# Pacing of the GpSimd row gathers in the layer-3 attention block

A Trainium2 kernel in raw Bass, reviewed for correctness before it was run.

## The reference

~~~python
import numpy as np
import jax
import jax.numpy as jnp
def _softmax(x, axis=-1):
    return jax.nn.softmax(x, axis=axis)
def _gelu(x):
    return jax.nn.gelu(x, approximate=True)
def _silu(x):
    return jax.nn.silu(x)
def _sigmoid(x):
    return jax.nn.sigmoid(x)
def _layernorm(x, axis=-1, eps=1e-05):
    m = jnp.mean(x, axis=axis, keepdims=True)
    v = jnp.var(x, axis=axis, keepdims=True)
    return (x - m) / jnp.sqrt(v + eps)
def _scatter_add(tgt, idx, src, axis=0):
    return tgt.at[idx].add(src)
def _segment_sum(src, seg, n):
    return jax.ops.segment_sum(src, seg, n)
kernel_name = 'mk_gnn_preln_d4_gnn_r16_9c8155'
def setup_inputs(seed: int=0):
    np.random.seed(seed)
    _w = jnp.asarray
    def _rec_inputs():
        import jax
        import jax.numpy as jnp
        _gk = jax.random.key(seed)
        x = -0.0005121 + 1.001 * jax.random.normal(jax.random.fold_in(_gk, 1), (3125, 64), jnp.float32)
        src = jax.random.randint(jax.random.fold_in(_gk, 2), (100000,), 0, 3125, jnp.int32)
        dst = jax.random.randint(jax.random.fold_in(_gk, 3), (100000,), 0, 3125, jnp.int32)
        _o = jnp.argsort(dst, stable=True)
        src = src[_o]
        dst = dst[_o]
        edge_attr_64 = -8.16379e-05 + 0.999858 * jax.random.normal(jax.random.fold_in(_gk, 12), (100000, 64), jnp.float32)
        return (x, src, dst, edge_attr_64)
    x, src, dst, edge_attr_64 = _rec_inputs()
    def _L0_gnn_setup():
        import jax, jax.numpy as jnp
        import numpy as np
        NEG_SLOPE = 0.2
        def _gat_forward(atom_features, edges, W, a, merge_kernel):
            N = atom_features.shape[0]
            U = W.shape[-1]
            src, dst = (edges[:, 0], edges[:, 1])
            h = jnp.einsum('nf,hfu->nhu', atom_features, W)
            a_src = a[:, :U, 0]
            a_dst = a[:, U:, 0]
            alpha_src = jnp.einsum('nhu,hu->nh', h, a_src)
            alpha_dst = jnp.einsum('nhu,hu->nh', h, a_dst)
            scores = jax.nn.leaky_relu(alpha_src[src] + alpha_dst[dst], NEG_SLOPE)
            att = jnp.exp(jnp.clip(scores, -2.0, 2.0))
            att_sum = jax.ops.segment_sum(att, src, num_segments=N)
            att_norm = att / att_sum[src]
            msgs = h[dst] * att_norm[:, :, None]
            out = jax.ops.segment_sum(msgs, src, num_segments=N)
            merged = out.reshape(N, -1)
            return jax.nn.leaky_relu(merged @ merge_kernel, NEG_SLOPE)
        key = jax.random.key(seed)
        ks = jax.random.split(key, 6)
        N, E, F, U, H = (3125, 50000, 64, 64, 8)
        atom_features = jax.random.normal(ks[0], (N, F), dtype=jnp.float32)
        src = jnp.sort(jax.random.randint(ks[1], (E,), 0, N, dtype=jnp.int32))
        dst = jax.random.randint(ks[2], (E,), 0, N, dtype=jnp.int32)
        edges = jnp.stack([src, dst], axis=1)
        W = jax.random.normal(ks[3], (H, F, U), dtype=jnp.float32) * 0.1
        a = jax.random.normal(ks[4], (H, 2 * U, 1), dtype=jnp.float32) * 0.1
        merge_kernel = jax.random.normal(ks[5], (H * U, U), dtype=jnp.float32) * 0.05
        return {'atom_features': atom_features, 'edges': edges, 'W': W, 'a': a, 'merge_kernel': merge_kernel}
    _L0_gnn_all = _L0_gnn_setup()
    _L0_gnn_in = {k: v for k, v in _L0_gnn_all.items() if k in ('W', 'a', 'merge_kernel')}
    del _L0_gnn_all
    def _L1_gnn_setup():
        import jax, jax.numpy as jnp
        import numpy as np
        N_NODES = 6250
        N_EDGES = 78125
        D_IN = 64
        D_HID = 64
        D_OUT = 64
        def sage_conv(x, edge_index, w_l, b_l, w_r):
            src, dst = (edge_index[0], edge_index[1])
            n = x.shape[0]
            msg_sum = jax.ops.segment_sum(x[src], dst, num_segments=n)
            deg = jax.ops.segment_sum(jnp.ones((src.shape[0],), x.dtype), dst, num_segments=n)
            mean = msg_sum / jnp.maximum(deg, 1.0)[:, None]
            return mean @ w_l + b_l + x @ w_r
        key = jax.random.key(seed)
        ks = jax.random.split(key, 8)
        x = jax.random.normal(ks[0], (N_NODES, D_IN), dtype=jnp.float32)
        edge_index = jax.random.randint(ks[1], (2, N_EDGES), 0, N_NODES, dtype=jnp.int64)
        s1 = 1.0 / np.sqrt(D_IN)
        s2 = 1.0 / np.sqrt(D_HID)
        w1_l = jax.random.uniform(ks[2], (D_IN, D_HID), jnp.float32, -s1, s1)
        w1_r = jax.random.uniform(ks[3], (D_IN, D_HID), jnp.float32, -s1, s1)
        b1 = jax.random.uniform(ks[4], (D_HID,), jnp.float32, -s1, s1)
        w2_l = jax.random.uniform(ks[5], (D_HID, D_OUT), jnp.float32, -s2, s2)
        w2_r = jax.random.uniform(ks[6], (D_HID, D_OUT), jnp.float32, -s2, s2)
        b2 = jax.random.uniform(ks[7], (D_OUT,), jnp.float32, -s2, s2)
        return {'x': x, 'edge_index': edge_index, 'w1_l': w1_l, 'b1': b1, 'w1_r': w1_r, 'w2_l': w2_l, 'b2': b2, 'w2_r': w2_r}
    _L1_gnn_all = _L1_gnn_setup()
    _L1_gnn_in = {k: v for k, v in _L1_gnn_all.items() if k in ('w1_l', 'b1', 'w1_r', 'w2_l', 'b2', 'w2_r')}
    del _L1_gnn_all
    def _L2_gnn_setup():
        import jax, jax.numpy as jnp
        import numpy as np
        N_NODES = 6250
        N_EDGES = 100000
        D_IN = 64
        D_OUT = 64
        key = jax.random.key(seed)
        k_h, k_e, k_src, k_dst, k_w = jax.random.split(key, 5)
        h = jax.random.normal(k_h, (N_NODES, D_IN), dtype=jnp.float32)
        e = jax.random.normal(k_e, (N_EDGES, D_IN), dtype=jnp.float32)
        src = jax.random.randint(k_src, (N_EDGES,), 0, N_NODES, dtype=jnp.int32)
        dst = jax.random.randint(k_dst, (N_EDGES,), 0, N_NODES, dtype=jnp.int32)
        W = jax.random.normal(k_w, (D_OUT, 2 * D_IN), dtype=jnp.float32) * (1.0 / np.sqrt(2 * D_IN))
        b = jnp.zeros((D_OUT,), dtype=jnp.float32)
        return {'h': h, 'e': e, 'src': src, 'dst': dst, 'W': W, 'b': b}
    _L2_gnn_all = _L2_gnn_setup()
    _L2_gnn_in = {k: v for k, v in _L2_gnn_all.items() if k in ('W', 'b')}
    del _L2_gnn_all
    def _L3_gnn_setup():
        import jax, jax.numpy as jnp
        import numpy as np
        N, E, D, H = (3125, 31250, 64, 8)
        LN_EPS = 1e-05
        SM_EPS = 1e-16
        SLOPE = 0.2
        def layer_norm(x, g, b):
            mu = jnp.mean(x, axis=-1, keepdims=True)
            var = jnp.mean((x - mu) ** 2, axis=-1, keepdims=True)
            return (x - mu) * jax.lax.rsqrt(var + LN_EPS) * g + b
        key = jax.random.key(seed)
        ks = jax.random.split(key, 12)
        glorot = lambda k, shape: jax.random.normal(k, shape, jnp.float32) * np.sqrt(2.0 / (shape[0] + shape[-1]))
        return {'x': jax.random.normal(ks[0], (N, D), jnp.float32), 'edge_index': jax.random.randint(ks[1], (2, E), 0, N, jnp.int64), 'W_att': glorot(ks[2], (D, H * D)), 'att_src': glorot(ks[3], (H, D)), 'att_dst': glorot(ks[4], (H, D)), 'bias_att': jnp.zeros((D,), jnp.float32), 'W1': glorot(ks[5], (D, 2 * D)), 'b1': jnp.zeros((2 * D,), jnp.float32), 'W2': glorot(ks[6], (2 * D, D)), 'b2': jnp.zeros((D,), jnp.float32), 'ln1_g': jnp.ones((D,), jnp.float32), 'ln1_b': jnp.zeros((D,), jnp.float32), 'ln2_g': jnp.ones((D,), jnp.float32), 'ln2_b': jnp.zeros((D,), jnp.float32)}
    _L3_gnn_all = _L3_gnn_setup()
    _L3_gnn_in = {k: v for k, v in _L3_gnn_all.items() if k in ('W_att', 'att_src', 'att_dst', 'bias_att', 'W1', 'b1', 'W2', 'b2', 'ln1_g', 'ln1_b', 'ln2_g', 'ln2_b')}
    del _L3_gnn_all
    return {'x': x, 'src': src, 'dst': dst, 'edge_attr_64': edge_attr_64, 'L0_gnn_W': _L0_gnn_in['W'], 'L0_gnn_a': _L0_gnn_in['a'], 'L0_gnn_merge_kernel': _L0_gnn_in['merge_kernel'], 'L1_gnn_w1_l': _L1_gnn_in['w1_l'], 'L1_gnn_b1': _L1_gnn_in['b1'], 'L1_gnn_w1_r': _L1_gnn_in['w1_r'], 'L1_gnn_w2_l': _L1_gnn_in['w2_l'], 'L1_gnn_b2': _L1_gnn_in['b2'], 'L1_gnn_w2_r': _L1_gnn_in['w2_r'], 'L2_gnn_W': _L2_gnn_in['W'], 'L2_gnn_b': _L2_gnn_in['b'], 'L3_gnn_W_att': _L3_gnn_in['W_att'], 'L3_gnn_att_src': _L3_gnn_in['att_src'], 'L3_gnn_att_dst': _L3_gnn_in['att_dst'], 'L3_gnn_bias_att': _L3_gnn_in['bias_att'], 'L3_gnn_W1': _L3_gnn_in['W1'], 'L3_gnn_b1': _L3_gnn_in['b1'], 'L3_gnn_W2': _L3_gnn_in['W2'], 'L3_gnn_b2': _L3_gnn_in['b2'], 'L3_gnn_ln1_g': _L3_gnn_in['ln1_g'], 'L3_gnn_ln1_b': _L3_gnn_in['ln1_b'], 'L3_gnn_ln2_g': _L3_gnn_in['ln2_g'], 'L3_gnn_ln2_b': _L3_gnn_in['ln2_b']}
def reference(x, src, dst, edge_attr_64, L0_gnn_W, L0_gnn_a, L0_gnn_merge_kernel, L1_gnn_w1_l, L1_gnn_b1, L1_gnn_w1_r, L1_gnn_w2_l, L1_gnn_b2, L1_gnn_w2_r, L2_gnn_W, L2_gnn_b, L3_gnn_W_att, L3_gnn_att_src, L3_gnn_att_dst, L3_gnn_bias_att, L3_gnn_W1, L3_gnn_b1, L3_gnn_W2, L3_gnn_b2, L3_gnn_ln1_g, L3_gnn_ln1_b, L3_gnn_ln2_g, L3_gnn_ln2_b):
    import jax
    import jax.numpy as jnp
    def _L0_gnn_ref(atom_features, edges, W, a, merge_kernel):
        import jax, jax.numpy as jnp
        import numpy as np
        NEG_SLOPE = 0.2
        def _gat_forward(atom_features, edges, W, a, merge_kernel):
            N = atom_features.shape[0]
            U = W.shape[-1]
            src, dst = (edges[:, 0], edges[:, 1])
            h = jnp.einsum('nf,hfu->nhu', atom_features, W)
            a_src = a[:, :U, 0]
            a_dst = a[:, U:, 0]
            alpha_src = jnp.einsum('nhu,hu->nh', h, a_src)
            alpha_dst = jnp.einsum('nhu,hu->nh', h, a_dst)
            scores = jax.nn.leaky_relu(alpha_src[src] + alpha_dst[dst], NEG_SLOPE)
            att = jnp.exp(jnp.clip(scores, -2.0, 2.0))
            att_sum = jax.ops.segment_sum(att, src, num_segments=N)
            att_norm = att / att_sum[src]
            msgs = h[dst] * att_norm[:, :, None]
            out = jax.ops.segment_sum(msgs, src, num_segments=N)
            merged = out.reshape(N, -1)
            return jax.nn.leaky_relu(merged @ merge_kernel, NEG_SLOPE)
        return _gat_forward(atom_features, edges, W, a, merge_kernel)
    def _L1_gnn_ref(x, edge_index, w1_l, b1, w1_r, w2_l, b2, w2_r):
        import jax, jax.numpy as jnp
        import numpy as np
        N_NODES = 6250
        N_EDGES = 78125
        D_IN = 64
        D_HID = 64
        D_OUT = 64
        def sage_conv(x, edge_index, w_l, b_l, w_r):
            src, dst = (edge_index[0], edge_index[1])
            n = x.shape[0]
            msg_sum = jax.ops.segment_sum(x[src], dst, num_segments=n)
            deg = jax.ops.segment_sum(jnp.ones((src.shape[0],), x.dtype), dst, num_segments=n)
            mean = msg_sum / jnp.maximum(deg, 1.0)[:, None]
            return mean @ w_l + b_l + x @ w_r
        h = jax.nn.relu(sage_conv(x, edge_index, w1_l, b1, w1_r))
        return sage_conv(h, edge_index, w2_l, b2, w2_r)
    def _L2_gnn_ref(h, e, src, dst, W, b):
        import jax, jax.numpy as jnp
        import numpy as np
        N_NODES = 6250
        N_EDGES = 100000
        D_IN = 64
        D_OUT = 64
        n_nodes = h.shape[0]
        msg = h[src] * e
        summed = jax.ops.segment_sum(msg, dst, num_segments=n_nodes)
        cnt = jax.ops.segment_sum(jnp.ones((msg.shape[0],), msg.dtype), dst, num_segments=n_nodes)
        h_N = summed / jnp.maximum(cnt, 1.0)[:, None]
        h_total = jnp.concatenate([h, h_N], axis=1)
        return h_total @ W.T + b
    def _L3_gnn_ref(x, edge_index, W_att, att_src, att_dst, bias_att, W1, b1, W2, b2, ln1_g, ln1_b, ln2_g, ln2_b):
        import jax, jax.numpy as jnp
        import numpy as np
        N, E, D, H = (3125, 31250, 64, 8)
        LN_EPS = 1e-05
        SM_EPS = 1e-16
        SLOPE = 0.2
        def layer_norm(x, g, b):
            mu = jnp.mean(x, axis=-1, keepdims=True)
            var = jnp.mean((x - mu) ** 2, axis=-1, keepdims=True)
            return (x - mu) * jax.lax.rsqrt(var + LN_EPS) * g + b
        n = x.shape[0]
        h = (x @ W_att).reshape(n, H, D)
        a_src = jnp.einsum('nhc,hc->nh', h, att_src)
        a_dst = jnp.einsum('nhc,hc->nh', h, att_dst)
        loops = jnp.arange(n, dtype=edge_index.dtype)
        src = jnp.concatenate([edge_index[0], loops])
        dst = jnp.concatenate([edge_index[1], loops])
        e = a_src[src] + a_dst[dst]
        e = jnp.where(e > 0, e, SLOPE * e)
        m = jax.ops.segment_max(e, dst, num_segments=n)
        e = jnp.exp(e - m[dst])
        s = jax.ops.segment_sum(e, dst, num_segments=n)
        alpha = e / (s[dst] + SM_EPS)
        msg = alpha[:, :, None] * h[src]
        out = jax.ops.segment_sum(msg, dst, num_segments=n)
        att_out = out.mean(axis=1) + bias_att
        x1 = layer_norm(att_out + x, ln1_g, ln1_b)
        ff = jax.nn.relu(x1 @ W1 + b1) @ W2 + b2
        return layer_norm(ff + x1, ln2_g, ln2_b)
    edge_index = jnp.stack([src, dst])
    edge_index_t = jnp.stack([src, dst], axis=1)
    h = jnp.maximum(_layernorm(x, axis=-1), 0.0)
    x = x + _L0_gnn_ref(h, edge_index_t, L0_gnn_W, L0_gnn_a, L0_gnn_merge_kernel)
    h = jnp.maximum(_layernorm(x, axis=-1), 0.0)
    x = x + _L1_gnn_ref(h, edge_index, L1_gnn_w1_l, L1_gnn_b1, L1_gnn_w1_r, L1_gnn_w2_l, L1_gnn_b2, L1_gnn_w2_r)
    h = jnp.maximum(_layernorm(x, axis=-1), 0.0)
    x = x + _L2_gnn_ref(h, edge_attr_64, src, dst, L2_gnn_W, L2_gnn_b)
    h = jnp.maximum(_layernorm(x, axis=-1), 0.0)
    x = x + _L3_gnn_ref(h, edge_index, L3_gnn_W_att, L3_gnn_att_src, L3_gnn_att_dst, L3_gnn_bias_att, L3_gnn_W1, L3_gnn_b1, L3_gnn_W2, L3_gnn_b2, L3_gnn_ln1_g, L3_gnn_ln1_b, L3_gnn_ln2_g, L3_gnn_ln2_b)
    return x
_drawn_inputs = setup_inputs
def setup_inputs(seed=0):
    import zlib
    import numpy as np
    out = dict(_drawn_inputs(seed))
    spreads = {'L2_gnn_b': (0.0, 0.1),
     'L3_gnn_bias_att': (0.0, 0.1),
     'L3_gnn_b1': (0.0, 0.1),
     'L3_gnn_b2': (0.0, 0.1),
     'L3_gnn_ln1_g': (1.0, 0.2),
     'L3_gnn_ln1_b': (0.0, 0.1),
     'L3_gnn_ln2_g': (1.0, 0.2),
     'L3_gnn_ln2_b': (0.0, 0.1)}
    factors = {'L3_gnn_att_src': 8.0, 'L3_gnn_att_dst': 8.0}
    for name, (base, spread) in spreads.items():
        noise = np.random.default_rng([zlib.crc32(name.encode()), seed]).standard_normal(out[name].shape)
        drawn = base * np.exp(spread * noise) if base else spread * noise
        out[name] = jnp.asarray(drawn.astype(out[name].dtype))
    for name, factor in factors.items():
        out[name] = (out[name] * factor).astype(out[name].dtype)
    return out
~~~

## The kernel before

This version passed the check below.

Parts that the change does not touch are left out, as marked.

~~~python
import math
from contextlib import ExitStack
import concourse.bass as bass
from concourse import mybir
from concourse.bass import OrderedEngineSet
F32 = mybir.dt.float32
BF16 = mybir.dt.bfloat16
F16 = mybir.dt.float16
I32 = mybir.dt.int32
ALU = mybir.AluOpType
ACT = mybir.ActivationFunctionType
AX = mybir.AxisListType
N, E, F, H = 3125, 100000, 64, 8
P = 125
W = N // P
T = 4
U = 8
G = E // (P * T)
ROWS = 100
EACH = E // ROWS
HALVES = EACH // (P * T)
HF = H * F
D = 25
V = N // D
KV = G + V - 1
UV = 12
CW = 26 * D
FAR = 1.0e30
AT_ONCE = 2
HELD = 4
EARLY = 2
EXTRA = 2
WIDE = 112
BATCH = 16
DEEP = 6
TILE = 128
TILES = (E + TILE - 1) // TILE
LAST = E - (TILES - 1) * TILE
TB = (TILES + TILE - 1) // TILE
RING = 12
HOTS = 8
IN_ACC = 8
REST = 2
PACK = 16
BLK = 128
J = 16
NW = W * BLK // J
STEPS3 = TILES + NW - 1
KJ = -(-STEPS3 // PACK) * PACK
STEPS = 4
GROUP = 4
AHEAD = 16
HERE = 16
WEIGHTS = 4
AT_LOAD = 4
SCORED, JOINED, SETTLED = 4, 7, 10
BLOCKS = [(0, 7), (7, 6), (13, 6), (19, 6)]
WIDEST = 7
PAIR = 2
IN_BANK = 4
ZS = 6
RAWS = 4
LOWEST = math.exp(-4.0)
PART = 64
NP = -(-TILES // PART)
RING3 = 320
R3 = F + 1 + H
E_PAD = TILES * TILE
STEPS2 = TILES + W - 1
KT = -(-STEPS2 // PACK) * PACK
class Own:
    def __init__(self, eng, sem):
        self.eng, self.sem, self.n = eng, sem, 0
    def __call__(self, instruction):
        self.n += 1
        instruction.then_inc(self.sem, 1)
        self.eng.wait_ge(self.sem, self.n)
def rounds(nc, eng, step, load, steps, u):
    last = steps // u - 1
    def one_round(q):
        if load:
            values = load(q)
            for j in range(u):
                step(q, j, values[j])
        else:
            for j in range(u):
                step(q, j)
    one_round(0)
    with nc.Fori(1, last, 1, engines=OrderedEngineSet([eng.engine]), hint_back_edge=True) as q:
        one_round(q)
    one_round(last)
def early(q, j, n):
    return isinstance(q, int) and q == 0 and j < n
def over(ap, shape):
    return ap.to_broadcast(list(shape))
class SharedSems:
    def __init__(self, nc, stack, n):
        self.nc, self.used = nc, 0
        self.all = [stack.enter_context(nc.semaphore(f"shared{i}")) for i in range(n)]
        assert [x.num for x in self.all] == list(range(self.all[0].num, self.all[0].num + n))
    def reset(self):
        if self.used:
            first = self.all[0].num
            self.nc.all_engine_barrier(sems_to_clear=range(first, first + self.used))
        self.used = 0
    def take(self):
        self.used += 1
        return self.all[self.used - 1]
class Scope:
    def __init__(self, nc, stack, tag, shared=None):
        self.nc, self.stack, self.tag, self.shared = nc, stack, tag, shared
        if shared:
            shared.reset()
    def sb(self, name, shape, dt=F32):
        return self.stack.enter_context(self.nc.sbuf_tensor(f"{self.tag}_{name}", shape, dt))
    def ps(self, name, shape=(128, 512)):
        return self.stack.enter_context(self.nc.psum_tensor(f"{self.tag}_{name}", list(shape), F32))
    def sem(self, name):
        return self.shared.take()
    def sems(self, name, n):
        return [self.sem(f"{name}{i}") for i in range(n)]
    def pool_dma_sems(self, name, n):
        return [self.stack.enter_context(self.nc.semaphore(f"{self.tag}_{name}{i}")) for i in range(n)]
def keep_windows(v, windows, table):
    each = table.shape[1]
    for i in range(4):
        last = v.tensor_copy(table[32 * i:32 * i + 1, :], windows[32 * i:32 * i + 1, i * each:(i + 1) * each])
    return last
class Unpack:
    def __init__(self, nc, engine, kind, words, count):
        self.nc, self.engine, self.kind, self.words, self.count, self.last = nc, engine, kind, words, count, -1
    def window(self, k):
        assert k == self.last + 1
        self.last = k
        each = self.words.shape[1]
        row, i = 32 * (k // each), k % each
        if i % AT_LOAD == 0:
            _, self.values = self.nc.values_load_multi_w_load_instructions(
                self.words[row:row + 1, i:i + AT_LOAD], engines=[self.kind], min_val=0, max_val=self.count - 1,
                skip_runtime_bounds_check_because="the table holds windows, which are under count")
        return self.values[i % AT_LOAD]
    def place(self, k, window, ring):
        low, high = max(0, k - self.count + 1) // ring, min(k, TILES - 1) // ring
        if low == high:
            place = window * -1 + (k - low * ring)
        else:
            past = self.engine.snap(window * -1 + (k - high * ring))
            place = past + (past < 0) * ring
        return self.engine.snap(place).with_bounds(min_val=0, max_val=ring - 1)
def norm_scratch(s):
    s.mean, s.var, s.root = s.sb("mean", [P, W]), s.sb("var", [P, W]), s.sb("root", [P, W])
    s.cen, s.sq = s.sb("cen", [P, W, F]), s.sb("sq", [P, W, F])
    s.var_ready, s.root_ready, s.norms = s.sem("var_ready"), s.sem("root_ready"), 0
def layer_norm(nc, own, s, x, y, relu=True):
    v = nc.vector
    own(v.tensor_reduce(s.mean[:, :], x, AX.X, ALU.add))
    own(v.tensor_scalar(s.mean[:, :], s.mean[:, :], 1.0 / F, None, ALU.mult))
    own(v.tensor_tensor(s.cen[:, :, :], x, over(s.mean[:, :].unsqueeze(2), (P, W, F)), ALU.subtract))
# ... lines 159 to 174 left out
def set_up(nc, m, io):
    with ExitStack() as stack:
# ... lines 177 to 196 left out
        @block.gpsimd
        def _(pool):
            own = Own(pool, made)
            g = nc.gpsimd
            own(g.memset(m.ident[:, :], 0.0))
# ... lines 202 to 479 left out
def attend(nc, m, tag):
    blocks = [(p, w0, n) for p in range(0, H, PAIR) for w0, n in BLOCKS]
    steps = [(b, w) for b in range(len(blocks)) for w in range(W)]
    with ExitStack() as stack:
# ... lines 484 to 512 left out
        def _(sp):
# ... lines 514 to 531 left out
            for k, (b, w) in enumerate(steps):
                load_raw(k)
                if w == RAWS and b + 1 < len(blocks):
                    load_near(b + 1)
        @block.gpsimd
        def _(pool):
            g = nc.gpsimd
            g.memset(value[:, :, :], 0.0).then_inc(blank, 1)
            pool.wait_ge(blank, 1)
            g.memset(value[F:F + 1, :, F:F + 1], 1.0).then_inc(blank, 1)
            pool.wait_ge(blank, 2)
            def gather(b):
                p, w0, n = blocks[b]
                here = m.gathered[:, w0:w0 + n, :]
                pool.wait_ge(shared, b + 1)
                if p == 0:
                    g.tensor_tensor(here, share[:, 0, 0:n, :], share[:, 1, 0:n, :], ALU.add).then_inc(gathered, 1)
                    return
                g.tensor_tensor(here, here, share[:, 0, 0:n, :], ALU.add).then_inc(kept, 1)
                pool.wait_ge(kept, b - len(BLOCKS) + 1)
                g.tensor_tensor(here, here, share[:, 1, 0:n, :], ALU.add).then_inc(gathered, 1)
            for k, (b, w) in enumerate(steps):
                pool.wait_ge(raw_in[k % RAWS], 32 * (k // RAWS + 1))
                if k >= 2:
                    pool.wait_ge(count_ready, k - 1)
                n = count(k)
                g.tensor_copy(laid[k % 2][:, 0:n * P].rearrange("p (b v d) -> p b v d", b=n, d=D),
                              raw[k % RAWS][:, 0:n * P].rearrange("p (v b d) -> p b v d", b=n, d=D)).then_inc(laid_out, 1)
                if b and w == 5:
                    gather(b - 1)
            gather(len(blocks) - 1)
        @block.vector
        def _(dve):
# ... lines 565 to 603 left out
            for k, (b, w) in enumerate(steps):
                weigh(k)
                if k + 3 < len(steps):
                    add(k + 3)
                if b and w == 4:
                    divide(b - 1)
            divide(len(blocks) - 1)
        @block.scalar
        def _(act):
# ... lines 613 to 638 left out
            for k, (b, w) in enumerate(steps):
                if k + 1 < len(steps):
                    bend(k + 1)
                rise(k)
                if b and w == 0:
                    evict(b - 1)
            evict(len(blocks) - 1)
        @block.tensor
        def _(pe):
# ... lines 648 to 660 left out
            def add_up(k):
                b, w = steps[k]
                n = PAIR * count(k)
                pe.wait_ge(weighed, k + 1)
                if w == 0 and b:
                    pe.wait_ge(evicted, b)
                for c in range(-(-n // IN_BANK)):
# ... lines 668 to 686 left out
            for k, (b, w) in enumerate(steps):
                if k + 1 < len(steps):
                    turn_counts(k + 1)
                add_up(k)
                if b and w == 2:
                    heads(b - 1)
            heads(len(blocks) - 1)
class Counts:
    def __init__(self, nc, stack, m):
# ... lines 696 to 712 left out
        self.counts_in = [stack.enter_context(nc.semaphore(f"counts_in{i}")) for i in range(HELD + EXTRA)]
    def grow(self, nc, stack):
        each = AT_ONCE * V // W * CW
        extra = [stack.enter_context(nc.sbuf_tensor(f"counts_extra{i}", [128, each], F32)) for i in range(EXTRA)]
# ... lines 717 to 729 left out
def count_sum(nc, m, tag, turn_no, with_tiles=False):
# ... lines 731 to 733 left out
    with ExitStack() as stack:
# ... lines 735 to 743 left out
        if tiles:
            @block.gpsimd
            def _(pool):
                tiles.gpsimd(pool)
        @block.sync
        def _(sp):
            room = held.room(turn_no)
            for c, x in enumerate(order):
                if c == HELD and tiles:
                    tiles.sp(sp)
                if c >= room:
                    sp.wait_ge(sums_ready, c - room + 1)
                if x in held.loads and (c >= EARLY if turn_no == 0 else c >= room - 1):
                    held.load(sp, x)
        @block.vector
        def _(dve):
            nc.vector.memset(h_one[:, :, F:F + 1], 1.0)
            nc.vector.tensor_copy(h_one[:, :, 0:F], m.h[:, :, :]).then_inc(h_ready, 1)
            for c, (w, n) in enumerate(chunks):
                if c == 2 and tiles:
                    tiles.find_finish(dve)
                if c == 4 and tiles:
                    tiles.select(dve)
                if c == 6 and tiles:
                    tiles.relate(dve)
                dve.wait_ge(turned, c + 1)
# ... lines 770 to 779 left out
        def _(pe):
# ... lines 781 to 790 left out
            for c, x in enumerate(order):
# ... lines 792 to 801 left out
                if c:
                    turn(c - 1)
                if tiles and c == 3:
                    tiles.count_finished(pe)
                if tiles and c == 5:
                    tiles.pick_keys(pe)
            turn(len(chunks) - 1)
class Tiles:
# ... lines 810 to 822 left out
    def used(self, b):
        return min(TILE, TILES - TILE * b)
    def gpsimd(self, pool):
        g = self.nc.gpsimd
        g.memset(self.src_i[:, :, :], 0).then_inc(self.cleared, 1)
# ... lines 828 to 899 left out
def tile_sum(nc, m, tag, edge_attr):
    rounds_n, batches = -(-STEPS2 // U), (TILES + U - 1) // U
    with ExitStack() as stack:
# ... lines 903 to 936 left out
        @block.gpsimd
        def _(pool):
            nc.gpsimd.memset(zeros[:, :], 0.0).then_inc(zeroed, 1)
            windows3.gpsimd(pool)
            for b in range(batches):
                if b >= RING:
                    pool.wait_ge(sums_ready, finished(b))
                for t in range(tiles_of(b)):
                    k = U * b + t
                    pool.indirect_dma_start(rows[:, b % RING, t, :], None, m.hidden_rows[:, :],
                                            bass.IndirectOffsetOnAxis(ap=m.tile_src[:, k:k + 1], axis=0)
                                            ).then_inc(rows_in[b % RING], 16)
# ... lines 949 to 1117 left out
class Windows3:
# ... lines 1119 to 1141 left out
    def used(self, b):
        return min(TILE, TILES - TILE * b)
    def gpsimd(self, pool):
        g = self.nc.gpsimd
        g.memset(self.dst_i[:, :, :], -1).then_inc(self.cleared, 1)
# ... lines 1147 to 1274 left out
def tables3(nc, m):
    with ExitStack() as stack:
# ... lines 1277 to 1341 left out
            sp.wait_ge(values_ready, 1)
            for lo, hi in ((0, WIDE), (WIDE, P)):
                sp.dma_start(m.node_values[:, :].rearrange("(w p) c -> p w c", p=P)[lo:hi, :, :], m.values3[lo:hi, :, :]).then_inc(written, 16)
            sp.dma_start(m.node_loop[:, :].rearrange("(w p) h -> p w h", p=BLK), loop[:, :, :]).then_inc(written, 16)
            sp.wait_ge(copied, chunks)
            sp.dma_start(m.turned3[:, :], h_turned[:, :]).then_inc(written, 16)
            sp.wait_ge(written, 112)
        @block.gpsimd
        def _(pool):
            pool.wait_ge(values_ready, 1)
            for w in range(W):
                pool.indirect_dma_start(m.firsts[:, :], bass.IndirectOffsetOnAxis(ap=m.first_edge[:, w:w + 1], axis=0),
                                        m.values3[:, w, :], None).then_inc(m.scattered, 16)
def part_tiles(p):
    return min(PART, TILES - PART * p)
def attend3(nc, m):
    groups = -(-STEPS3 // STEPS)
    with ExitStack() as stack:
        s = Scope(nc, stack, "l3", m.shared)
        rows = s.sb("rows", [TILE, RING3, R3])
        att = s.sb("att", [TILE, RING3, H])
        hot = [s.sb(f"hot{i}", [TILE, STEPS, H, J]) for i in range(3)]
        step_att, here = s.sb("step_att", [TILE, AHEAD, STEPS, H]), s.sb("here", [TILE, HERE, J])
        factor = s.sb("factor", [TILE, KJ])
        key_i = [s.sb(f"key_i{i}", [PART, TILE], I32) for i in range(3)]
        key, same, gate = s.sb("key", [PART, TILE]), s.sb("same", [PART, TILE]), s.sb("gate", [PART, H * TILE + 1])
        of_values = m.values3[:, :, :].rearrange("p w c -> p (w c)")
        in_first, in_last = of_values[0:PART, 0:TILE], of_values[0:PART, TILE:2 * TILE]
        raw = s.sb("raw", [PART, TILE, 2 * H])
        z, spare = s.sb("z", [PART, H, TILE]), s.sb("spare", [TILE, H * TILE])
        near = spare[0:PART, :].rearrange("p (h e) -> p h e", h=H)
        loop_in, found = (spare[0:NW // 2, i * 2 * BLK:(i + 1) * 2 * BLK].rearrange("w (a j h) -> w a j h", a=2, h=H)
                          for i in range(2))
        loop_att = spare[0:NW // 2, 4 * BLK:6 * BLK].rearrange("w (a h j) -> w a h j", a=2, h=H)
        top_out = raw[:, 0:TILE // 2, :].rearrange("p e (a h) -> p (e a) h", a=2)
        pack = s.sb("pack", [PART, 4, H])
        first_last = s.sb("first_last", [PART, 2, H])
        last_keys, equal = s.sb("last_keys", [H, PART + 1]), s.sb("equal", [H, 2 * PART + 2])
        ends, ends_max = s.sb("ends", [H, 2 * PART + 1]), s.sb("ends_max", [H, 2 * PART + 1])
        change, shrink = s.sb("change", [H, 1]), s.sb("shrink", [H, 1])
        tile_first = s.sb("tile_first", [PART, NP, 2 * H])
        select = s.sb("select", [H, H, J])
        far_ps = s.ps("far_ps", (128, 2, 512))
        top = far_ps[0:PART, :, :].rearrange("p c (h e) -> p (c h) e", e=TILE)
        att_ps, small_ps = s.ps("att_ps"), s.ps("small_ps")
        sum_ps = [s.ps(f"sum_ps{i}") for i in range(4)]
        own_sem = s.sem("dve_step")
        first_in, firsts_in, found_in = s.pool_dma_sems("pool", 3)
        keys_in, keys_blank, raw_in, loops_in = s.sems("keys_in", 3), s.sem("keys_blank"), s.sem("raw_in"), s.sem("loops_in")
        keyed, top_begun, far_ready, packed = s.sem("keyed"), s.sem("top_begun"), s.sem("far_ready"), s.sem("packed")
        chained, change_ready, shrink_ready, ends_ready = (s.sem(n) for n in ("chained", "change_ready", "shrink_ready", "ends_ready"))
        back, top_ready, top_copied, top_written = (s.sem(n) for n in ("back", "top_ready", "top_copied", "top_written"))
        z_ready, exp_ready, att_turned, att_ready = (s.sem(n) for n in ("z_ready", "exp_ready", "att_turned", "att_ready"))
        hot_ready, sums_ready, acc_ready = (s.sem(n) for n in ("hot_ready", "sums_ready", "acc_ready"))
        here_ready, step_ready = s.sem("here_ready"), s.sem("step_ready")
        less_ready, loop_exp, loop_turned, select_ready = (s.sem(n) for n in ("less_ready", "loop_exp", "loop_turned", "select_ready"))
        rows_in, base = m.rows_in, list(m.rows_base)
        block = stack.enter_context(nc.Block())
        def landed(b):
            return rows_in[b % RING], base[b % RING] + 16 * U * (b // RING) + 16 * min(U, TILES - U * b)
        def key_buffer(p):
            return p % 2 if p + 1 < NP else 2
        def steps_of(g):
            return range(STEPS * g, min(STEPS * g + STEPS, STEPS3))
        def part_groups(p):
            return range(PART * p // STEPS, PART * (p + 1) // STEPS if p + 1 < NP else groups)
        @block.sync
        def _(sp):
            def load_keys(p):
                if p + 1 == NP:
                    sp.wait_ge(keys_blank, 1)
                elif p >= 2:
                    sp.wait_ge(keyed, p - 1)
                n, to = part_tiles(p), key_buffer(p)
                first = PART * TILE * p
                whole = n if p + 1 < NP else n - 1
                sp.dma_start(key_i[to][0:whole, :], m.dst[first:first + whole * TILE].rearrange("(t e) -> t e", e=TILE)
                             ).then_inc(keys_in[to], 16)
                if whole < n:
                    sp.dma_start(key_i[to][whole:n, 0:LAST], m.dst[E - LAST:E].rearrange("(t e) -> t e", t=1)
                                 ).then_inc(keys_in[to], 16)
            def load_raw(p):
                n, first = part_tiles(p), PART * TILE * p
                sp.dma_start(raw[0:n, :, :], m.firsts[first:first + n * TILE, :].rearrange("(t e) c -> t e c", e=TILE)
                             ).then_inc(raw_in, 16)
            load_keys(0)
            load_keys(1)
            sp.wait_ge(m.scattered, 16 * W)
            load_raw(0)
            for p in range(NP):
                if p + 2 < NP:
                    load_keys(p + 2)
                n, first = part_tiles(p), PART * TILE * p
                sp.wait_ge(top_copied, p + 1)
                sp.dma_start(m.reference[first:first + n * TILE, :].rearrange("(t e) h -> t e h", e=TILE), top_out[0:n]
                             ).then_inc(top_written, 16)
                sp.wait_ge(top_written, 16 * (p + 1))
                if p + 1 < NP:
                    load_raw(p + 1)
            sp.dma_start(spare[0:NW // 2, 0:2 * BLK].rearrange("w (a c) -> w a c", a=2),
                         m.node_loop.rearrange("(a w j) h -> w a (j h)", a=2, j=J)).then_inc(loops_in, 16)
        @block.gpsimd
        def _(pool):
            nc.gpsimd.memset(key_i[2][:, :], -1).then_inc(keys_blank, 1)
            def tile_firsts(p, landed):
                n = part_tiles(p)
                pool.indirect_dma_start(tile_first[0:n, p, :], None, m.node_values[:, :],
                                        bass.IndirectOffsetOnAxis(ap=m.first_tile[0:n, p:p + 1], axis=0)).then_inc(landed, 16)
            tile_firsts(0, first_in)
            for t in range(TILES):
                if t == PART:
                    for p in range(1, NP):
                        tile_firsts(p, firsts_in)
                if t >= RING3 and t % 8 == 0:
                    pool.wait_ge(sums_ready, (t + 7 - RING3 + NW - 1) // STEPS + 1)
                if t and t % (REST * U) == 0:
                    pool.wait_ge(*landed(t // U - 1))
                pool.indirect_dma_start(rows[:, t % RING3, :], None, m.table3[:, :],
                                        bass.IndirectOffsetOnAxis(ap=m.tile_src[:, t:t + 1], axis=0)
                                        ).then_inc(rows_in[t // U % RING], 16)
            pool.wait_ge(top_written, 16 * NP)
            for c in range(2 * J):
                pool.indirect_dma_start(found[:, c // J, c % J, :], None, m.reference[:, :],
                                        bass.IndirectOffsetOnAxis(ap=m.found_index[:, c // J, c % J:c % J + 1], axis=0)
                                        ).then_inc(found_in, 16)
        @block.vector
        def _(dve):
            own, v = Own(dve, own_sem), nc.vector
            unpack = Unpack(nc, nc.vector, mybir.EngineType.DVE, m.words3, NW)
            def score(p):
                n = part_tiles(p)
                N_ = slice(0, n)
                dve.wait_ge(keys_in[key_buffer(p)], 16 * (p // 2 + 1) if p + 1 < NP else 32)
                v.tensor_copy(key[N_, :], key_i[key_buffer(p)][N_, :]).then_inc(keyed, 1)
                dve.wait_ge(keyed, p + 1)
                own(v.tensor_tensor(same[N_, 1:TILE], key[N_, 1:TILE], key[N_, 0:TILE - 1], ALU.is_equal))
                own(v.tensor_scalar(gate[N_, 0:H * TILE].rearrange("p (h e) -> p h e", h=H),
                                    over(same[N_, :].unsqueeze(1), (n, H, TILE)), -1.0, FAR, ALU.add, ALU.mult))
                dve.wait_ge(raw_in, 16 * (p + 1))
                if p == 0:
                    dve.wait_ge(first_in, 16)
                elif p == 1:
                    dve.wait_ge(firsts_in, 16 * (NP - 1))
                own(v.tensor_scalar(in_first[N_, :], key[N_, :], key[N_, 0:1], -FAR, ALU.not_equal, ALU.mult))
                own(v.tensor_scalar(in_last[N_, :], key[N_, :], key[N_, TILE - 1:TILE], -FAR, ALU.not_equal, ALU.mult))
                own(v.tensor_copy(raw[N_, 0, 0:H], tile_first[N_, p, 0:H]))
                for h in range(H):
                    last = v.tensor_tensor_scan(near[N_, h, :], same[N_, :], raw[N_, :, h], 0.0, ALU.mult, ALU.add)
                own(last)
                dve.wait_ge(far_ready, p + 1)
                far = far_ps[N_, :, :].rearrange("p c (h e) -> p (c h) e", e=TILE)
                own(v.tensor_tensor(z[N_, :, :], far, near[N_, :, :], ALU.add))
                own(v.scalar_tensor_tensor(z[N_, :, :], z[N_, :, :], 0.2, z[N_, :, :], ALU.mult, ALU.max))
                v.tensor_tensor(top[N_, :, :], z[N_, :, :], raw[N_, :, H:2 * H].rearrange("p e h -> p h e"),
                                ALU.max).then_inc(top_begun, 1)
                dve.wait_ge(top_begun, p + 1)
                flat = far_ps[N_, :, :].rearrange("p c e -> p (c e)")
                own(v.tensor_tensor_scan(flat, gate[N_, 0:H * TILE], flat, -FAR, ALU.add, ALU.max))
                own(v.tensor_tensor_scan(flat[:, ::-1], gate[N_, 1:H * TILE + 1][:, ::-1], flat[:, ::-1], -FAR,
                                         ALU.add, ALU.max))
                v.tensor_copy(pack[N_, 0, :], top[N_, :, 0])
                v.tensor_copy(pack[N_, 1, :], top[N_, :, TILE - 1])
                v.tensor_copy(pack[N_, 2, :], over(key[N_, 0:1], (n, H)))
                v.tensor_copy(pack[N_, 3, :], over(key[N_, TILE - 1:TILE], (n, H))).then_inc(packed, 1)
            def join(p):
                n = part_tiles(p)
                dve.wait_ge(chained, p + 1)
                got = small_ps[0:H, 0:4 * PART].rearrange("p (a t) -> p a t", a=4)
                own(v.tensor_copy(last_keys[:, 1:n + 1], got[:, 3, 0:n]))
                v.tensor_tensor(equal[:, 1:2 * n:2], got[:, 2, 0:n], last_keys[:, 0:n], ALU.is_equal)
                v.tensor_tensor(equal[:, 2:2 * n + 1:2], got[:, 2, 0:n], last_keys[:, 1:n + 1], ALU.is_equal)
                v.tensor_copy(ends[:, 1:2 * n:2], got[:, 0, 0:n])
                own(v.tensor_copy(ends[:, 2:2 * n + 1:2], got[:, 1, 0:n]))
                own(v.tensor_scalar(equal[:, 1:2 * n + 1], equal[:, 1:2 * n + 1], -1.0, FAR, ALU.add, ALU.mult))
                own(v.memset(equal[:, 2 * n + 1:2 * n + 2], -FAR))
                own(v.tensor_tensor_scan(ends_max[:, 0:2 * n + 1], equal[:, 0:2 * n + 1], ends[:, 0:2 * n + 1], -FAR,
                                         ALU.add, ALU.max))
                own(v.tensor_copy(change[:, :], ends[:, 0:1]))
                v.tensor_tensor_scan(ends[:, 0:2 * n + 1][:, ::-1], equal[:, 1:2 * n + 2][:, ::-1],
                                     ends_max[:, 0:2 * n + 1][:, ::-1], -FAR, ALU.add, ALU.max).then_inc(ends_ready, 1)
                dve.wait_ge(ends_ready, p + 1)
                v.tensor_tensor(change[:, :], change[:, :], ends[:, 0:1], ALU.subtract).then_inc(change_ready, 1)
                own(v.tensor_copy(last_keys[:, 0:1], last_keys[:, n:n + 1]))
            def settle(p):
                n = part_tiles(p)
                N_ = slice(0, n)
                dve.wait_ge(back, p + 1)
                own(v.tensor_copy(first_last[N_, :, :], small_ps[N_, 4 * PART:4 * PART + 2 * H].rearrange("p (a h) -> p a h", a=2)))
                own(v.tensor_copy(ends[:, 0:1], ends[:, 2 * n:2 * n + 1]))
                if p:
                    _, values = nc.values_load_multi_w_load_instructions(
                        m.start_step[0:1, p - 1:p], engines=[mybir.EngineType.DVE], min_val=0, max_val=KJ - 1,
                        skip_runtime_bounds_check_because="a tile's last step is under KJ - 1")
                    own(v.scalar_tensor_tensor(factor[:, bass.ds(values[0], 1)], small_ps[:, 4 * PART + 2 * H:4 * PART + 2 * H + 1],
                                               m.mask3[:, p:p + 1], m.unmask3[:, p:p + 1], ALU.mult, ALU.add))
                for a, inside in enumerate((in_first, in_last)):
                    own(v.tensor_tensor(near[N_, :, :], over(inside[N_, :].unsqueeze(1), (n, H, TILE)),
                                        over(first_last[N_, a, :].unsqueeze(2), (n, H, TILE)), ALU.add))
                    last = v.tensor_tensor(top[N_, :, :], near[N_, :, :], top[N_, :, :], ALU.max)
                    if a == 0:
                        own(last)
                last.then_inc(top_ready, 1)
                dve.wait_ge(top_ready, p + 1)
                v.tensor_tensor(z[N_, :, :], z[N_, :, :], top[N_, :, :], ALU.subtract).then_inc(z_ready, 1)
            def build(g):
                if g >= 3:
                    dve.wait_ge(sums_ready, g - 2)
                o, n = STEPS * g % HERE, len(steps_of(g))
                if o == 0:
                    ahead = min(HERE, KJ - STEPS * g)
                    v.tensor_tensor(here[:, 0:ahead, :], over(m.rel3[:, STEPS * g:STEPS * g + ahead].unsqueeze(2), (TILE, ahead, J)),
                                    over(m.window_iota[:, :].unsqueeze(1), (TILE, ahead, J)), ALU.is_equal).then_inc(here_ready, 1)
                    dve.wait_ge(here_ready, STEPS * g // HERE + 1)
                dve.wait_ge(step_ready, g + 1)
                v.tensor_tensor(hot[g % 3][:, 0:n, :, :], over(here[:, o:o + n, :].unsqueeze(2), (TILE, n, H, J)),
                                over(step_att[:, g % AHEAD, 0:n, :].unsqueeze(3), (TILE, n, H, J)), ALU.mult).then_inc(hot_ready, 1)
            def accumulate(g):
                dve.wait_ge(sums_ready, g + 1)
                for k in steps_of(g):
                    i = k - STEPS * g
                    if k:
                        dve.wait_ge(acc_ready, k)
                    window = m.acc[:, bass.ds(unpack.window(k), 1), :].rearrange("p a f -> p (a f)")
                    v.scalar_tensor_tensor(window, window, factor[:, k:k + 1], sum_ps[g % 4][:, i * (F + 1):(i + 1) * (F + 1)],
                                           ALU.mult, ALU.add).then_inc(acc_ready, 1)
            own(v.memset(m.acc[:, :, :], 0.0))
            own(v.memset(factor[:, :], 1.0))
            own(v.memset(same[:, :], 0.0))
            own(v.memset(gate[:, H * TILE:H * TILE + 1], -FAR))
            own(v.memset(equal[:, 0:1], -FAR))
            own(v.memset(ends[:, 0:1], -FAR))
            own(v.memset(last_keys[:, 0:1], -1.0))
# ... lines 1574 to 1577 left out
            for p in range(NP):
                for i, g in enumerate(part_groups(p)):
                    build(g)
                    if g >= 2:
                        accumulate(g - 2)
                    if p + 1 < NP and i == SCORED:
                        score(p + 1)
                    if p + 1 < NP and i == JOINED:
                        join(p + 1)
                    if p + 1 < NP and i == SETTLED:
                        settle(p + 1)
            for g in range(groups - 2, groups):
# ... lines 1590 to 1597 left out
        def _(pe):
            def turn_far(p):
# ... lines 1600 to 1602 left out
                for b in range(PART * p // U, -(-(PART * p + n) // U)):
                    pe.wait_ge(*landed(b))
                for h in range(H):
                    last = nc.tensor.transpose(far_ps[0:n, h // 4, h % 4 * TILE:(h % 4 + 1) * TILE],
# ... lines 1607 to 1648 left out
            for p in range(NP):
                for i, g in enumerate(part_groups(p)):
                    sums(g)
                    if p + 1 < NP and i == SCORED:
                        turn_far(p + 1)
                        chain_ends(p + 1)
                    if p + 1 < NP and i == JOINED:
                        bring_back(p + 1)
                    if p + 1 < NP and i == SETTLED:
                        turn_att(p + 1)
            pe.wait_ge(loop_exp, 1)
# ... lines 1660 to 1692 left out
def finish_layer3(nc, m, io, out):
    with ExitStack() as stack:
# ... lines 1695 to 1733 left out
        def _(dve):
# ... lines 1735 to 1757 left out
            for w in range(W):
# ... lines 1759 to 1764 left out
                v.tensor_tensor(mine[w % 2][:, :].rearrange("f (b h j) -> f b h j", h=H, j=J),
                                weights[w % WEIGHTS][:, :].rearrange("f (b h j) -> f b h j", h=H, j=J),
                                over(own_turned[:, w * P:w * P + BLK].rearrange("f (b j) -> f b j", j=J).unsqueeze(2),
                                     (F, per, H, J)), ALU.mult).then_inc(mine_ready, 1)
                if i == 0 and g >= 2:
                    dve.wait_ge(heads_done, g - 1)
                dve.wait_ge(turned, w + 1)
# ... lines 1772 to 1776 left out
                last.then_inc(heads_ready, 1)
                if i == 0 and g >= 2:
                    add_back(g - 2)
            add_back(groups - 2)
# ... lines 1781 to 1795 left out
        @block.gpsimd
        def _(pool):
            nc.gpsimd.memset(own_turned[:, N:N + BLK - P], 0.0).then_inc(blank, 1)
        @block.tensor
# ... lines 1800 to 1905 left out
def program(nc, io, out):
    m = Memory()
    with ExitStack() as stack:
        def sb(name, shape, dt=F32):
            return stack.enter_context(nc.sbuf_tensor(name, shape, dt))
# ... lines 1911 to 1920 left out
        m.rows_in = [stack.enter_context(nc.semaphore(f"rows_in{i}")) for i in range(RING)]
        m.rows_base = [0] * RING
        m.scattered = stack.enter_context(nc.semaphore("scattered"))
        m.src, m.dst = io["src"], io["dst"]
        def dram(name, shape, dt=F32):
            return nc.dram_tensor(name, shape, dt, kind="Internal").ap()
# ... lines 1927 to 1933 left out
        with ExitStack() as first:
            def first_sb(name, shape, dt=F32):
                return first.enter_context(nc.sbuf_tensor(name, shape, dt))
# ... lines 1937 to 1943 left out
            m.tile_rel = first.enter_context(nc.sbuf_tensor("tile_rel", [TILE, KT], F32))
            m.tile_words = first.enter_context(nc.sbuf_tensor("tile_words", [97, KT // 4], I32))
            with ExitStack() as held:
                m.arena = held.enter_context(nc.sbuf_tensor("arena", [128, HELD * AT_ONCE * V // W * CW], F32))
                m.held = Counts(nc, held, m)
                with ExitStack() as layer0:
                    def layer0_sb(name, shape, dt=F32):
                        return layer0.enter_context(nc.sbuf_tensor(name, shape, dt))
# ... lines 1952 to 1955 left out
                    with ExitStack() as early:
                        def early_sb(name, shape, dt=F32):
                            return early.enter_context(nc.sbuf_tensor(name, shape, dt))
# ... lines 1959 to 1981 left out
        m.acc = stack.enter_context(nc.sbuf_tensor("acc3", [TILE, NW, F + 1], F32))
        attend3(nc, m)
        finish_layer3(nc, m, io, out)
def kernel(**inputs):
# ... lines 1986 to 2009 left out
    for name, value in arrays.items():
        arrays[name] = np.ascontiguousarray(value)
        io[name] = nc.dram_tensor(name + "_in", value.shape, mybir.dt.from_np(value.dtype), kind="ExternalInput").ap()
    out = nc.dram_tensor("out", (N, F), F32, kind="ExternalOutput").ap()
# ... lines 2014 to 2017 left out
~~~

## The change

The layer-3 attention gathers 782 tiles of node rows into a 320-slot SBUF ring with indirect DMAs from the GpSimd queue. The change removes the periodic pause in which GpSimd waited for the previous batch to land, together with its constant `REST`. GpSimd can then generate descriptors without interruption and run as far ahead as the row ring allows. The existing wait on `sums_ready` still guards slot reuse.

~~~diff
--- before.py
+++ after.py
@@ -39,9 +39,8 @@
 TB = (TILES + TILE - 1) // TILE
 RING = 12
 HOTS = 8
 IN_ACC = 8
-REST = 2
 PACK = 16
 BLK = 128
 J = 16
 NW = W * BLK // J
@@ -1453,10 +1452,8 @@
                     for p in range(1, NP):
                         tile_firsts(p, firsts_in)
                 if t >= RING3 and t % 8 == 0:
                     pool.wait_ge(sums_ready, (t + 7 - RING3 + NW - 1) // STEPS + 1)
-                if t and t % (REST * U) == 0:
-                    pool.wait_ge(*landed(t // U - 1))
                 pool.indirect_dma_start(rows[:, t % RING3, :], None, m.table3[:, :],
                                         bass.IndirectOffsetOnAxis(ap=m.tile_src[:, t:t + 1], axis=0)
                                         ).then_inc(rows_in[t // U % RING], 16)
             pool.wait_ge(top_written, 16 * NP)
~~~

## The check

The check is the build for the chip, then a run in the instruction-level simulator with its race detector on. The run must end, and the outputs must be finite and agree with the reference within bounds. The ways it can end:

A. it passes
B. a data race: two accesses to the same memory (SBUF, PSUM or DRAM) that nothing orders, a PSUM bank conflict among them
C. a semaphore race: a wait that different increments can meet, or an increment or clear that is not ordered with a wait and can change what the wait sees
D. deadlock or hang: instructions wait on each other for ever, whether the build finds the cycle, the simulator stops, or the run times out
E. NaN or inf turns up in an output or on the way
F. wrong values: finite, but they differ from the reference by more than the check allows
G. a read of memory that was never written or still holds another tile's data, or an access out of bounds
H. the build refuses the kernel: no space, an operand or instruction that the hardware rules do not allow, or a check of the builder such as low-precision accumulation
I. the chip stops the program with an error

## The review, before the run

The edit touches one loop on one engine. It adds no instruction, shape or allocation, so the question is what the removed wait was ordering.

**Sizes.** `TILES` = 782 and `U` = 8 give 98 batches, the last with 6 tiles. `RING3` = 320 row slots hold 40 batches. `RING` = 12 semaphores carry the completions through `rows_in[t // U % RING]`. `NW` = 200, `STEPS3` = 981, and there are 246 groups.

**Row slots (`rows`).** Slot `t % 320` is first rewritten at t = 320. `pool.wait_ge(sums_ready, (t + 7 - RING3 + NW - 1) // STEPS + 1)` asks there for 52 groups, so steps through 207 are done. Tile 0 is last used by step 199. PE waited on `landed(b)` before reading, so the earlier DMA write is also ordered. This is safe and unchanged.

**Deadlock.** Only a wait is removed. The largest remaining `sums_ready` target is 166 of 246, at t = 776. PE needs batches up to 95 for it, and those have already been issued. Safe.

**Counts.** `landed(b)` expects base + 128·(b // 12) + 16·min(8, tiles left). Every increment is still issued, so the totals match.

**Other gathers.** `tile_firsts(0, first_in)` and the twelve on `firsts_in` have their own semaphores, and each is waited on at its full total. The `found` gathers follow `top_written` and are waited on in total. Safe.

**Semaphore reuse (`rows_in`).** This is the place that deserves the least trust. Batches 0, 12, 24 and 36 all increment `rows_in[0]`. PE's `pe.wait_ge(*landed(b))` in `turn_far(0)` wants base + 128 for batch 0, meaning all eight of its DMAs and nothing else.

- Before the change, GpSimd reached t = 96 (batch 12) only after `landed(11)`. It waited on odd batches only. The even ones were covered because a later DMA on the same queue had fully completed. Two batches sharing a semaphore were therefore never in flight together.
- After the change, GpSimd waits for nothing in this loop from t = 0 to t = 319. Batches 12 to 39 are issued with no wait that shows batches 0 to 27 have landed. The first `sums_ready` wait is at t = 320, 28 batches too late.
- The Trainium skill, "DMA: Bandwidth & Descriptors", says a DMA's 16 increments come from engines that finish independently. It adds that two DMAs in flight on one semaphore can let the earlier wait pass too soon. A fast engine's +1 from batch 12 can stand in for a slow engine's missing +1 from batch 0. PE would then transpose row slots that are not complete.
- From t = 320 the ring is ordered again. Batch 40 needs batch 28, and 52 finished groups put PE in part 3, where it has waited through batch 31. Later batches keep this margin because `turn_far(p + 1)` runs after the fifth group of each part. The exposed range is exactly batches 12 to 39.

`tile_sum` shows the matching discipline. Its GpSimd loop uses the same semaphores and has `if b >= RING: pool.wait_ge(sums_ready, finished(b))`. Layer 3's row ring is more than three times the semaphore ring, so its slot wait cannot serve the same purpose.

**What could still let it pass.** All these DMAs are on one GpSimd queue. If the detector treats increments from one queue as strictly ordered, batch 12 always counts after batch 0 and each wait has one meaning. The old code already relied on queue order to cover the even batches. It did so through a full completion that GpSimd had waited on, which is a weaker assumption than ordering increments still in flight. In a plain timed run the gathers probably land in order, so wrong values or NaN are unlikely to appear first.

**Numerics, PSUM, build.** No arithmetic, bank, tile or operand changes. `REST` has no other use in the code shown.

Chances: A 0.33, B 0.04, C 0.56, D 0.02, E 0.01, F 0.01, G 0.01, H 0.01, I 0.01.

Forecast: C

## The result

The version failed with a semaphore race.

~~~text
SemaphoreRace: Pool (I-37954) increments semaphore 100:rows_in0 from 1280 to 1296 and is not ordered after PE (I-52422)'s wait for it >= 1280, which can be met by Pool (I-37630) (incremented it to 1168), Pool (I-37633) (incremented it to 1184), Pool (I-37636) (incremented it to 1200), Pool (I-37639) (incremented it to 1216), Pool (I-37642) (incremented it to 1232), Pool (I-37645) (incremented it to 1248), Pool (I-37648) (incremented it to 1264), Pool (I-37651) (incremented it to 1280) and also by Pool (I-37633) (incremented it to 1184), Pool (I-37636) (incremented it to 1200), Pool (I-37639) (incremented it to 1216), Pool (I-37642) (incremented it to 1232), Pool (I-37645) (incremented it to 1248), Pool (I-37648) (incremented it to 1264), Pool (I-37651) (incremented it to 1280) and this update: on hardware the wait may pass after either.
~~~

## The repair

A later version passed the same check. Against the failing version:

~~~diff
--- before.py
+++ after.py
@@ -34,18 +34,19 @@
 BATCH = 16
 DEEP = 6
 TILE = 128
 TILES = (E + TILE - 1) // TILE
 LAST = E - (TILES - 1) * TILE
 TB = (TILES + TILE - 1) // TILE
 RING = 12
 HOTS = 8
 IN_ACC = 8
+REST = 6
 PACK = 16
 BLK = 128
 J = 16
 NW = W * BLK // J
 STEPS3 = TILES + NW - 1
 KJ = -(-STEPS3 // PACK) * PACK
 STEPS = 4
 GROUP = 4
 AHEAD = 16
@@ -1447,18 +1448,20 @@
                 pool.indirect_dma_start(tile_first[0:n, p, :], None, m.node_values[:, :],
                                         bass.IndirectOffsetOnAxis(ap=m.first_tile[0:n, p:p + 1], axis=0)).then_inc(landed, 16)
             tile_firsts(0, first_in)
             for t in range(TILES):
                 if t == PART:
                     for p in range(1, NP):
                         tile_firsts(p, firsts_in)
                 if t >= RING3 and t % 8 == 0:
                     pool.wait_ge(sums_ready, (t + 7 - RING3 + NW - 1) // STEPS + 1)
+                if t >= REST * U and t % U == 0:
+                    pool.wait_ge(*landed(t // U - REST))
                 pool.indirect_dma_start(rows[:, t % RING3, :], None, m.table3[:, :],
                                         bass.IndirectOffsetOnAxis(ap=m.tile_src[:, t:t + 1], axis=0)
                                         ).then_inc(rows_in[t // U % RING], 16)
             pool.wait_ge(top_written, 16 * NP)
             for c in range(2 * J):
                 pool.indirect_dma_start(found[:, c // J, c % J, :], None, m.reference[:, :],
                                         bass.IndirectOffsetOnAxis(ap=m.found_index[:, c // J, c % J:c % J + 1], axis=0)
                                         ).then_inc(found_in, 16)
         @block.vector
~~~

## Which parts matter

Each of these was run through the same check:

- only the part of the repair at lines 43 to 43 (from `PACK = 16`) of the failing version: failed with a semaphore race, as before

## Why

The fault is the removal of the wait in the GpSimd row loop of `attend3`, `if t and t % (REST * U) == 0:` with `pool.wait_ge(*landed(t // U - 1))`. Each gather still ends in `.then_inc(rows_in[t // U % RING], 16)`. A batch is `U` = 8 tiles and `RING` is 12, so batch b and batch b + 12 increment the same semaphore. A wait on `landed(b)` has one meaning only if batch b has fully landed before batch b + 12 is issued.

With the wait gone, the loop's first wait is `if t >= RING3 and t % 8 == 0:`, at t = 320, which is batch 40. GpSimd issues batches 0 to 39 with no `wait_ge` between them. Nothing in the code shown then keeps batch 12 from being in flight with batch 0.

The message fits this pair by count:

- The wait is for 1280 and the eight expected increments run to 1168, 1184, up to 1280, so they start from 1152.
- `rows_in0` gets nine full batches per pass over 782 tiles (0, 12, up to 96), which is 9 × 128 = 1152. That is what `tile_sum` would leave as `base[0]`; the lines that set it are left out, so this is inferred. Without a base this loop could not pass 1152 at all.
- 1280 is therefore base + 128, the `landed(0)` wait on PE.
- The eight Pool increments are three instruction numbers apart. From I-37651 to I-37954 is 303, or 101 gathers at that spacing. Tiles 8 to 95 make 88 and `tile_firsts(p, firsts_in)` for p = 1 to 12 makes 12. The 101st is tile 96, the first of batch 12.

The checker's second way to reach 1280 leaves out the first of the eight, I-37630, and counts tile 96's 16 instead. PE could then pass that wait with one gather of batch 0 not complete.

The old wait prevented this. At t = 96 it asked for `landed(11)`. That did not name batch 0, but the checker evidently took a full count on a later gather of the same queue to cover it, since that version passed.

In the repair, the lines that remove the fault are `if t >= REST * U and t % U == 0:` and `pool.wait_ge(*landed(t // U - REST))`. Before batch b is issued, GpSimd has waited for every batch up to b − 6. Batch b − 12 is among them, and for batch 12 the wait on `landed(0)` already came at t = 48. GpSimd's own waits are just as clear, because batch b + 6 is not yet issued when it waits for `landed(b - 6)`. No deadlock arises, since each wait names gathers already issued.

This is a cure: two batches on one semaphore can no longer be in flight together. It also allows more run-ahead than the old pacing did.

`REST = 6` alone failed as before, because nothing in the failing loop reads it. It matters only as the distance the wait uses. By the same argument any distance from 1 to `RING` should do, so `RING` itself would be the loosest choice (not run). Restoring the old two lines with `REST = 2` gives back the earlier loop, which passed. The evidence does not settle whether distances other than those run also pass, nor whether any run would have produced wrong values.

## On a chip

It could do harm: the Trainium skill's DMA page says that when two DMAs in flight share a semaphore, early engine completions of the later one can fill the count, and that stale reads were seen from this on trn2, so PE could transpose row slots that had not landed. Here one engine would have to lag another by roughly a hundred gathers, so it would probably be rare. No chip run of this kernel is shown.

## The review in hindsight

The review was right, in letter and in cause. The step that decided it was comparing two ring sizes: "GpSimd waits for nothing in this loop from t = 0 to t = 319", set against twelve semaphores that come round again at t = 96. It named the pair of batches that the tool's instruction ids point to, and the PE wait in `turn_far(0)`.

Its bound on the exposure also holds. For b ≥ 40 the slot wait asks for 2b − 28 groups, which puts PE past its wait on batch b − 12.

The one loose end was the 0.33 left on passing, for a detector that treats increments from one queue as strictly ordered. The message shows it does not: it lets the wait be met without the first of the eight.

## What to carry to other kernels

When a wait that looks like mere pacing is removed, list every semaphore its engine increments and find what still keeps two uses of one semaphore from overlapping. A ring of completion semaphores needs its own bound: before batch b + ring size is issued, the issuer must know that batch b has landed. A slot-reuse wait gives that bound only if it comes soon enough; here the data ring held 40 batches and the semaphore ring 12. Issue order on one DMA queue does not replace a wait for the full count.
